# A change to a kernel

A Trainium2 kernel in raw Bass. Each change is traced through the code before it is run; then its result is given, and at the end why.

## The inputs

From the reference program:

~~~python
kernel_name = 'mk_lm_tower_d1_tok_ids768_r4_43e9fb'
~~~

The reference program's inputs, by name, type and shape:

~~~text
x: int32 [64, 128]
L0_tok_weight: float32 [50257, 192]
L0_attn_gate1: float32 []
L0_attn_in_proj_w: float32 [1030, 192]
L0_attn_conv_w: float32 [640, 4]
L0_attn_conv_b: float32 [640]
L0_attn_dt_bias: float32 [6]
L0_attn_A_log: float32 [6]
L0_attn_D: float32 [6]
L0_attn_norm_w: float32 [384]
L0_attn_out_proj_w: float32 [192, 384]
L0_ffn_Wsc: float32 [192, 4]
L0_ffn_bsc: float32 [4]
L0_ffn_W1c: float32 [4, 192, 768]
L0_ffn_b1c: float32 [4, 768]
L0_ffn_W2c: float32 [4, 768, 192]
L0_ffn_b2c: float32 [4, 192]
L0_ffn_Wsu: float32 [192, 4]
L0_ffn_bsu: float32 [4]
L0_ffn_W1u: float32 [4, 192, 768]
L0_ffn_b1u: float32 [4, 768]
L0_ffn_W2u: float32 [4, 768, 192]
L0_ffn_b2u: float32 [4, 192]
~~~

## The kernel

This version passes the check below. Parts that the changes do not touch are left out, as marked.

~~~python
from contextlib import ExitStack
import concourse.bass as bass
from concourse import mybir
F32 = mybir.dt.float32
I32 = mybir.dt.int32
BF16 = mybir.dt.bfloat16
ALU = mybir.AluOpType
ACT = mybir.ActivationFunctionType
AX = mybir.AxisListType
ds = bass.ds
P = 128
SEQS, L = 64, 128
NT = SEQS * L
D = 192
DB = D - P
GS = 4
NG = SEQS // GS
# ... lines 18 to 23 left out
F = 768
FC = F // P
FH = F // 2
# ... lines 27 to 42 stand in the diff
MAGIC = 12582912.0
QMAX, QEPS, LNEPS = 127.0, 1e-8, 1e-5
NO_SLOT = 40000.0
STEPS = dict(quant=4, clip=4, tap=10, dt0=1, soft=12, ssd=4, h1=2, pick1=1, pick2=11, find=6)
def wait(eng, sem, value):
    if not (isinstance(value, int) and value <= 0):
        eng.wait_ge(sem, value)
def wait_apart(eng, sem, value, marks):
    if not (isinstance(value, int) and value <= 0):
        eng.wait_ge(sem, value)
        if not isinstance(value, int):
            eng.sem_inc(marks, 1)
class Chain:
    def __init__(self, eng, sem, turn, steps):
        self.eng, self.sem, self.base, self.steps, self.n = eng, sem, turn * steps, steps, 0
    def __call__(self, ins, marks=None):
        self.n += 1
        ins.then_inc(self.sem, 1)
        if marks is None:
            self.eng.wait_ge(self.sem, self.base + self.n)
        else:
            wait_apart(self.eng, self.sem, self.base + self.n, marks)
    def end(self):
# ... lines 66 to 82 left out
def build(nc, A, out):
    with ExitStack() as ctx:
        def sb(name, shape, dt=F32, c=ctx):
            return c.enter_context(nc.sbuf_tensor(name, shape, dt))
        def sem(name):
            return ctx.enter_context(nc.semaphore(name))
        def bank(name):
            return ctx.enter_context(nc.psum_tensor(name, [P, 512], F32))
        hr_dram = nc.dram_tensor("hr_dram", [NT + P, 2 * D], F32, kind="Internal").ap()
        list_c = nc.dram_tensor("list_c", [NLIST, 1], I32, kind="Internal").ap()
        list_u = nc.dram_tensor("list_u", [NLIST, 1], I32, kind="Internal").ap()
        out_rows = out.rearrange("b l c -> (b l) c")
        ident = sb("ident", [P, P])
# ... lines 96 to 107 left out
        ohu = sb("ohu", [P, SEQS, NE])
        acc = sb("acc", [P, GS + 1, NE])
        w1a = sb("w1a", [P, NE * F])
# ... lines 111 to 122 stand in the diff
        cw, cb = sb("cw", [P, XT, TAPS], c=a), sb("cb", [P, XT], c=a)
        wo = sb("wo", [P, ZT, D], c=a)
        nw, dskip = sb("nw", [P, ZT], c=a), sb("dskip", [P, ZT], c=a)
# ... lines 126 to 163 left out
        w1a_u = sb("w1a_u", [P, NE * F])
        w1b_u = sb("w1b_u", [P, NE * FH])
        w2s_u = sb("w2s_u", [P, NE * FC * D])
        b1s_u, b2s_u = sb("b1s_u", [P, NE * FC]), sb("b2s_u", [P, NE * D])
        key, cmp_, eqk = sb("key", [P, NE, SEQS]), sb("cmp_", [P, NE, SEQS]), sb("eqk", [P, NE, SEQS])
        scn, tmp = sb("scn", [P, NE, SEQS]), sb("tmp", [P, NE, SEQS])
        thr, cand, tot, step, need = (sb(n, [P, NE]) for n in ("thr", "cand", "tot", "step", "need"))
        zero = sb("zero", [P, SEQS])
# ... lines 172 to 187 stand in the diff
        PFC, OUTC = 0, 128
        s_ids, s_wa, s_wc, s_wu, s_fill = sem("token_ids"), sem("weights_a"), sem("weights_c"), sem("weights_u"), sem("lists_filled")
        s_const, s_prep, s_pe_, s_sig = sem("constants"), sem("prepared"), sem("exp_a_log"), sem("exp_gate")
        s_idx = sem("gather_index")
        s_gath = [sem(f"gathered{p}") for p in range(2)]
        s_ve, s_rstd, s_xn, s_hx = sem("var1"), sem("rstd1_s"), sem("xn_s"), sem("hx_s")
        s_tr1, s_xt = sem("transposed1"), sem("xt_s")
        s_mm, s_ci, s_cv, s_xbc, s_z = sem("projected"), sem("conv_started"), sem("conv_done"), sem("xbc_s"), sem("z_s")
        s_zc = sem("z_copied")
        s_nm2, s_nr2 = sem("mean_times_rstd"), sem("shift2_s")
        s_dab, s_u, s_dt = sem("dt_abs"), sem("dt_exp"), sem("dt_s")
        s_side, s_sdc, s_sdt = sem("side_products"), sem("side_copied"), sem("side_transposed")
        s_sl, s_sg, s_e, s_cx, s_xd, s_m, s_yp, s_yd, s_y2 = (sem(n) for n in (
            "seg_left", "seg_sums", "decays", "cb_and_x", "xd_s", "mixed", "y_product", "y_read", "y_gated"))
        s_sq, s_ms, s_rs, s_o, s_h1, s_ve2, s_rstd2, s_xn2 = (sem(n) for n in (
            "y_squared", "mean_square", "rms", "out_product", "h1_s", "var2", "rstd2_s", "xn2_s"))
        s_tr2, s_x2t, s_d, s_el, s_oh, s_pf, s_dest = (sem(n) for n in (
            "transposed2", "x2t_s", "logits", "router_exp", "one_hot", "prefixes", "dest_s"))
        s_st = [sem(f"stored{p}") for p in range(2)]
        s_sc = [sem(f"listed{p}") for p in range(2)]
        c_pool = sem("pool_chain")
        ch = {n: sem(f"chain_{n}") for n in STEPS}
        s_cmp, s_cnt, s_tab, s_slot = sem("compared"), sem("counted"), sem("tiles_listed"), sem("slots_found")
        s_s4 = sem("slot_copied")
        s_su = [sem(f"listed_u{p}") for p in range(2)]
        s_dts, s_free = sem("dt_values"), sem("stage_a_done")
        marks_dve, marks_pe, marks_pool, marks_act, marks_sp = (
            sem(f"marks_{n}") for n in ("dve", "pe", "pool", "act", "sp"))
        c_setup, c_find = sem("chain_setup"), sem("chain_lists")
        block = ctx.enter_context(nc.Block())
# ... lines 218 to 240 stand in the diff
        def load_expert(eng, e, to, names, done):
            w1a_, w1b_, w2_ = to
            w1, w2 = (A[n] for n in names)
            eng.dma_start(w1a_[:, ds(e * F, F)], w1[ds(e, 1), 0:P, :].rearrange("e p f -> p (e f)")).then_inc(done, 16)
            for n in range(2):
                eng.dma_start(w1b_[n * DB:(n + 1) * DB, ds(e * FH, FH)],
# ... lines 247 to 270 stand in the diff
            for dst_, src in (
                (win_a[:, :], A["w_in"][0:P, :]), (win_b[:, :], A["w_in"][P:D, :]),
# ... lines 273 to 281 left out
            ):
                sp.dma_start(dst_, src).then_inc(s_wa, 16)
            sp.wait_ge(s_const, 1)
            sp.dma_start(list_u.rearrange("(p n) o -> p (n o)", p=P), fill[:, :]).then_inc(s_fill, 16)
            sp.dma_start(hr_dram[NT:NT + P, :], zrow[:, :]).then_inc(s_fill, 16)
            sp.wait_ge(s_xn, 1)
            load_biases(sp, (b1s, b2s), ("b1c", "b2c"), s_wc)
            for e in range(NE):
                load_expert(sp, e, (w1a, w1b, w2s), ("w1c", "w2c"), s_wc)
            def body(i, u):
                g = stages(i, u)[3]
                if g is not None:
# ... lines 294 to 301 stand in the diff
            def link(ins):
                chain[0] += 1
                ins.then_inc(c_pool, 1)
                pool.wait_ge(c_pool, chain[0])
# ... lines 306 to 318 left out
            for s_ in (s_oh, s_el, s_dest, s_x2t, s_d, *s_st):
                pool.sem_inc(s_, CREDIT)
# ... lines 321 to 323 left out
            def gather(g, u):
# ... lines 325 to 328 left out
                for j in range(GS):
                    nc.gpsimd.indirect_dma_start(
                        out=gath[:, p, j, :], out_offset=None, in_=A["table"][:, :],
                        in_offset=bass.IndirectOffsetOnAxis(ap=gidx[:, p, j:j + 1], axis=0)).then_inc(s_gath[p], 16)
            def body(i, u):
# ... lines 334 to 357 left out
                if g1 is not None:
                    wait_apart(pool, s_ve, g1 + 1, marks_pool)
                    nc.gpsimd.tensor_tensor(rstd1[:, u % 2, :], ve1[:, u % 2, :], neghalf[:, :], ALU.pow).then_inc(s_rstd, 1)
                    first = isinstance(g1, int) and g1 == 0
# ... lines 362 to 388 left out
                if g5 is not None:
                    p = u % 2
                    wait_apart(pool, s_dest, CREDIT + g5 + 1, marks_pool)
                    for j in range(GS):
                        nc.gpsimd.indirect_dma_start(
                            out=list_c[:, :], out_offset=bass.IndirectOffsetOnAxis(ap=desti[:, p, j:j + 1], axis=0),
                            in_=toki[:, p, j:j + 1], in_offset=None).then_inc(s_sc[p], 16)
            gather(0, 0)
            for p in range(2):
                half = slice(p * (P // 2), (p + 1) * (P // 2))
                nc.gpsimd.dma_start(list_c.rearrange("(p n) o -> p (n o)", p=P)[half, :], fill[half, :]).then_inc(s_sc[p], 16)
            for p in range(2):
                pool.wait_ge(s_sc[p], FILLED)
            pool.wait_ge(s_fill, 32)
            pipeline(pool, body)
            def list_dropped(i, p, half):
                g = 2 * i + p
                if half == 0:
                    wait_apart(pool, s_su[p], 64 * i, marks_pool)
                    nc.gpsimd.tensor_copy(slot4[:, p, :], slot_u[:, ds(GS * g, GS)])
                    nc.gpsimd.tensor_copy(tok4[:, p, :], tok[:, ds(GS * g, GS)]).then_inc(s_s4, 1)
                    wait_apart(pool, s_s4, g + 1, marks_pool)
                for j in range(GS // 2 * half, GS // 2 * (half + 1)):
                    nc.gpsimd.indirect_dma_start(
# ... lines 413 to 477 stand in the diff
            nc.scalar.activation(nega[:, :], nega[:, :], ACT.Exp).then_inc(s_pe_, 1)
            nc.scalar.activation(gate[:, :], gate[:, :], ACT.Exp, scale=-1.0).then_inc(s_sig, 1)
            def body(i, u):
# ... lines 481 to 511 left out
                def from_tp(g, k, half):
                    rows = (P, DB)[half]
# ... lines 514 to 561 left out
                if g4 is not None:
                    p = (u + 1) % 2
                    act.wait_ge(s_nr2, g4 + 1)
                    for j in range(GS):
                        last = nc.scalar.activation(hr[:, p, j, D:2 * D], hr[:, p, j, 0:D], ACT.Identity,
# ... lines 567 to 612 stand in the diff
            pe.wait_ge(s_const, 1)
            pe.wait_ge(s_wa, n_wa)
            pe.wait_ge(s_prep, 1)
            def body(i, u):
# ... lines 617 to 693 left out
                def out_product(q):
                    if g4 is None:
                        return
                    wait(pe, s_h1, 2 * g4 + q)
                    if q == 0:
                        pe.wait_ge(s_ms, g4 + 1)
                        wait(pe, s_dab, cap(g4 + 3))
                        if not (isinstance(g4, int) and g4 < 1):
                            pe.wait_ge(s_d, CREDIT + g4)
                    for j in range(2):
                        for c in range(ZT):
                            last = mmul(misc[:, OUTC + j * D:OUTC + (j + 1) * D],
                                        ybuf[:, (u + 1) % 2, c, (2 * q + j) * L:(2 * q + j + 1) * L],
                                        wo[:, c, :], start=(c == 0), stop=(c == ZT - 1))
                    last.then_inc(s_o, 1)
                def to_tp(g, k, half):
                    if g is None:
                        return
                    rows, c0 = (P, DB)[half], half * P
# ... lines 713 to 766 left out
                prefixes()
                y(3)
# ... lines 769 to 827 stand in the diff
            ts, tt, stt = v.tensor_scalar, v.tensor_tensor, v.scalar_tensor_tensor
            n_setup = [0]
            def link(ins):
                n_setup[0] += 1
                ins.then_inc(c_setup, 1)
                dve.wait_ge(c_setup, n_setup[0])
# ... lines 834 to 838 left out
            ts(nega[:, :], nega[:, :], -1.0, None, ALU.mult).then_inc(s_prep, 1)
# ... lines 840 to 1058 left out
            def link(ins):
                nf[0] += 1
                ins.then_inc(c_find, 1)
                dve.wait_ge(c_find, nf[0])
            dve.wait_ge(s_dest, CREDIT + NG)
            dve.sem_inc(s_cmp, 1)
            link(v.tensor_copy(trow[:, 0, :], iota[:, :]))
            dve.wait_ge(s_cnt, 1)
            def turn_table(m, counts):
                link(tt(lst[:, 0, :], counts, base_e[:, :], ALU.subtract))
                link(ts(lst[:, 1, :], lst[:, 0, :], float(TL - 1), 1.0 / TL, ALU.add, ALU.mult))
                link(ts(lst[:, 1, :], lst[:, 1, :], 0.5 - 0.5 / TL, MAGIC, ALU.subtract, ALU.add))
                link(ts(lst[:, 1, :], lst[:, 1, :], MAGIC, None, ALU.subtract))
                link(ts(lst[:, 1, 0:1], lst[:, 1, 0:1], 1.0, None, ALU.max))
                link(v.tensor_copy(lst[:, 2, 0:1], lst[:, 1, 0:1]))
# ... lines 1074 to 1080 stand in the diff
                    link(ts(r[:, 3, :], r[:, 0, :], lst[:, 2, e:e + 1], None, ALU.is_ge))
                    tt(r[:, 2, :], r[:, 2, :], r[:, 3, :], ALU.add)
                    link(stt(out=r[:, 1, :], in0=r[:, 3, :], scalar=lst[:, 3, e:e + 1], in1=r[:, 1, :],
# ... lines 1084 to 1111 stand in the diff
            confb = conf[:, :].unsqueeze(1).broadcast_to([P, NE, SEQS])
            eb = lambda t_: t_[:, :].unsqueeze(2).broadcast_to([P, NE, SEQS])
            link(tt(key[:, :, :], by_e(ohc), confb, ALU.mult))
            link(stt(out=key[:, :, :], in0=by_e(ohc), scalar=1.0, in1=key[:, :, :], op0=ALU.subtract, op1=ALU.add))
            cnt = lambda t_: t_[:, 0:NE * SEQS].rearrange("p (e b) -> p e b", e=NE)
            counts = cnt(misc)
            link(tt(cand[:, :], thr[:, :], step[:, :], ALU.add))
            tt(cnt(cnt_a), key[:, :, :], eb(cand), ALU.is_ge).then_inc(s_cmp, 1)
            def search(t):
                link = Chain(dve, ch["find"], t, STEPS["find"])
                dve.wait_ge(s_cnt, t + 2)
                link(v.tensor_reduce(tot[:, :], counts, AX.X, ALU.add))
                link(ts(tot[:, :], tot[:, :], float(CAP), None, ALU.is_ge))
                link(tt(tot[:, :], tot[:, :], step[:, :], ALU.mult))
                link(tt(thr[:, :], thr[:, :], tot[:, :], ALU.add))
                link(ts(step[:, :], step[:, :], 0.5, None, ALU.mult))
                link(tt(cand[:, :], thr[:, :], step[:, :], ALU.add))
                link.end()
                tt(cnt(cnt_a), key[:, :, :], eb(cand), ALU.is_ge).then_inc(s_cmp, 1)
            def above():
# ... lines 1132 to 1135 left out
            def at_threshold():
# ... lines 1137 to 1145 left out
            def dropped():
                dve.wait_ge(s_cnt, BITS + 4)
# ... lines 1148 to 1160 left out
                tt(cnt(cnt_a), scn[:, :, :], cmp_[:, :, :], ALU.subtract).then_inc(s_cmp, 1)
            def slots():
                dve.wait_ge(s_cnt, BITS + 5)
                link(tt(tmp[:, :, :], counts, cmp_[:, :, :], ALU.mult))
                link(v.tensor_reduce(slotf[:, :], tmp[:, :, :].rearrange("p e b -> p b e"), AX.X, ALU.add))
                link(ts(drop[:, :], drop[:, :], -NO_SLOT, NO_SLOT, ALU.mult, ALU.add))
# ... lines 1167 to 1211 stand in the diff
           L0_attn_A_log, L0_attn_D, L0_attn_norm_w, L0_attn_out_proj_w, L0_ffn_Wsc, L0_ffn_bsc, L0_ffn_W1c, L0_ffn_b1c,
           L0_ffn_W2c, L0_ffn_b2c, L0_ffn_Wsu, L0_ffn_bsu, L0_ffn_W1u, L0_ffn_b1u, L0_ffn_W2u, L0_ffn_b2u):
    import numpy as np
    import concourse.bacc as bacc
    from concourse.bass_utils import run_bass_kernel_spmd as run
    def rows(v):
# ... lines 1218 to 1221 left out
        return np.concatenate([block for _, block in parts], axis=1)
    def by_part(b):
        return np.asarray(b).reshape(NE * FC, P).T
    a = {
# ... lines 1226 to 1230 left out
        "w_dt": columns((R8, zeros((D, DTR))), (DTR, np.asarray(L0_attn_in_proj_w).T[:, PROJ - HEADS:]),
                        (DTR + HEADS, zeros((D, SW - DTR - HEADS)))),
        "w_sq": columns((R8, zeros((P, MSR))), (MSR, np.ones((P, 1), np.float32)), (DTR, zeros((P, SW - DTR)))),
        "side_c": np.stack([
            np.tile(np.concatenate([L0_ffn_bsc, L0_ffn_bsu, np.full(1, LNEPS, np.float32), L0_attn_dt_bias,
                                    zeros(SW - DTR - HEADS)]), GS),
# ... lines 1237 to 1243 stand in the diff
    }
    nc = bacc.Bacc("TRN2", target_bir_lowering=False, num_devices=1)
    arrays, args = {}, {}
# ... lines 1247 to 1254 left out
~~~

## The check

Each version is built for the chip and then run in the instruction-level simulator with its race detector on. The run must end, and the outputs must be finite and agree with the reference within bounds. A version can fail by a data race, a semaphore race, a deadlock, NaN or inf, wrong values, a read of memory that it has not written, or a refusal by the build. The simulator fills memory that was never written with NaN and refuses most reads of bytes that still belong to an earlier tile.

## Change 1, to the kernel above

~~~diff
--- before.py
+++ after.py
@@ -27,16 +27,18 @@
 NE = 4
 CAP = NT // NE
 LIST = NT
-NLIST = NE * LIST + P
+NLIST = NE * LIST + 2 * P
 DUMMY = NT
-UT = 4
+UT = 2
 TL = UT * P
-TT = (NT // TL + NE, (NT - CAP) // TL + NE)
-TS = NT // TL
+TT = tuple((n // TL + NE + 1) // 2 for n in (NT, NT - CAP))
+LEAST = (NT // (2 * TL), 1)
 BITS = 28
 R8, MSR, DTR = 0, 2 * NE, 2 * NE + 1
-SEARCH = BITS // UT
-LISTING = SEARCH + 2
+RANKS = 4
+PER = 3
+SEARCH = BITS // (2 * PER)
+LISTING = SEARCH + 3
 CREDIT = 1
 SW = 32
 FILLED = 16
@@ -111,12 +113,12 @@
         w1b = sb("w1b", [P, NE * FH])
         w2s = sb("w2s", [P, NE * FC * D])
         b1s, b2s = sb("b1s", [P, NE * FC]), sb("b2s", [P, NE * D])
-        turn_of = [sb(f"turn_of{m}", [1, 2, TT[m] + 1], I32) for m in range(2)]
+        turn_of = [sb(f"turn_of{m}", [1, 2, 2 * TT[m] + 2], I32) for m in range(2)]
         turns_n = [sb(f"turns_n{m}", [1, 1], I32) for m in range(2)]
         lst = sb("lst", [1, 4, NE])
-        trow = sb("trow", [1, 4, TT[0] + 1])
+        trow = sb("trow", [1, 4, 2 * TT[0] + 2])
         slot_u = sb("slot_u", [P, SEQS], I32)
-        iota = sb("iota", [1, TT[0] + 1])
+        iota = sb("iota", [1, 2 * TT[0] + 2])
         base_e = sb("base_e", [1, NE])
         a = ctx.enter_context(ExitStack())
         win_a, win_b = sb("win_a", [P, PROJ], c=a), sb("win_b", [DB, PROJ], c=a)
@@ -172,16 +174,15 @@
         drop = sb("drop", [P, SEQS])
         slotf = sb("slotf", [P, SEQS])
         slot4, tok4 = sb("slot4", [P, 2, GS], I32), sb("tok4", [P, 2, GS], I32)
-        ids = sb("ids", [P, UT, 1], I32)
-        xg = sb("xg", [P, UT, 2 * D])
-        og = sb("og", [P, UT, D])
-        w1a_t, w1b_t = sb("w1a_t", [P, F]), sb("w1b_t", [P, FH])
-        ids_s = sb("ids_s", [P, UT, 1], I32)
-        fx_a, fx_b = sb("fx_a", [P, 2, P]), sb("fx_b", [P, 2, P])
+        ids, ids_s = sb("ids", [P, 2, UT], I32), sb("ids_s", [P, 2, UT], I32)
+        xg = sb("xg", [P, 2, UT, 2 * D])
+        og = sb("og", [P, 2, UT, D])
+        w1a_t, w1b_t = sb("w1a_t", [P, 2, F]), sb("w1b_t", [P, 2, FH])
+        fx_a, fx_b = sb("fx_a", [P, TL]), sb("fx_b", [P, TL])
         NC = NE * SEQS + NE
         cnt_a, cnt_b, ones_b, lt_b = (sb(n, [P, w], BF16) for n, w in (("cnt_a", NC), ("cnt_b", NC), ("ones_b", P), ("lt_b", P)))
-        ht = sb("ht", [P, 2, F])
-        osb = sb("osb", [P, UT, D])
+        ht = sb("ht", [P, 2, FC, TL])
+        osb = sb("osb", [P, 2, UT, D])
         tp, mm0, mm1, sg0, sg1, cx, yb, misc = (bank(n) for n in ("tp", "mm0", "mm1", "sg0", "sg1", "cx", "yb", "misc"))
         mm = [mm0, mm1]
         hid, outp = ((mm0, mm1), (sg0, sg1)), (cx, yb)
@@ -218,23 +219,28 @@
         hr_by_seq = hr_dram[0:NT, :].rearrange("(b l) c -> l b c", l=L)
         n_wa = 16 * 18
         n_w = 16 * (2 + 4 * NE)
-        def of_both(name):
-            return [sem(f"{name}{m}") for m in range(2)]
-        f_w, f_c, f_t, f_x, f_m1, f_ge, f_m2, f_r, f_o = (of_both(n) for n in (
-            "turn_weights", "tile_ids_copied",
-            "tile_transposed", "tile_x", "tile_hidden_product", "tile_gelu", "tile_out_product", "tile_rest", "tile_out"))
-        f_id, f_g, f_s = ([[sem(f"{n}{m}_{u}") for u in range(UT)] for m in range(2)]
-                          for n in ("tile_ids", "tile_gathered", "tile_scattered"))
-        s_first = sem("first_mixture_done")
-        def turn(i, body):
-            for u in range(UT):
-                body(i, u, i * UT + u)
-        def turns(eng, m, body, start=1):
-            n = 2 + eng.value_load(turns_n[m][0:1, 0:1], min_val=0, max_val=TT[m] - 2)
+        f_w, f_t, f_x, f_m1, f_ge, f_m2, f_r, f_o = (sem(n) for n in (
+            "unit_weights", "unit_transposed", "unit_x", "unit_hidden_product", "unit_gelu", "tile_out_product",
+            "unit_rest", "tile_out"))
+        f_id, f_is, f_g, f_og, f_s = ([sem(f"{n}{v}") for v in range(2)] for n in (
+            "unit_ids", "unit_ids_kept", "unit_gathered", "unit_out_gathered", "unit_scattered"))
+        def turn_count(eng, m):
+            return LEAST[m] + eng.value_load(turns_n[m][0:1, 0:1], min_val=0, max_val=TT[m] - LEAST[m])
+        def turn(m, i, turn_, body):
+            for v in range(2):
+                body(m, i, v, turn_)
+        def turns(eng, m, start, before, body):
+            n = turn_count(eng, m)
             with eng.Fori(start, TT[m]) as i:
                 with eng.If(i < n):
-                    turn(i, body)
+                    turn(m, i, i if m == 0 else i + before, body)
             return n
+        def unit_back(m, i, v, before, lag):
+            if lag == 1 and v == 1:
+                return m, i, 0
+            if m == 1 and isinstance(i, int) and i == 0:
+                m, i = 0, before
+            return m, i - 1, (v - lag) % 2
         def load_biases(eng, to, names, done):
             for dst_, name in zip(to, names):
                 eng.dma_start(dst_[:, :], A[name]).then_inc(done, 16)
@@ -247,24 +253,37 @@
                               w1[ds(e, 1), P:D, n * FH:(n + 1) * FH].rearrange("e p f -> p (e f)")).then_inc(done, 16)
             eng.dma_start(w2_[:, ds(e * FC * D, FC * D)].rearrange("p (c n) -> p c n", c=FC),
                           w2[ds(e, 1), :, :].rearrange("e (c p) n -> p (e c) n", p=P)).then_inc(done, 16)
-        def experts_sp(sp, m):
-            sp.wait_ge(s_tab, m + 1)
-            if m == 0:
-                sp.wait_ge(s_fill, 32)
-                for p in range(2):
-                    sp.wait_ge(s_sc[p], FILLED + 64 * (NG // 2))
-            else:
-                for p in range(2):
-                    sp.wait_ge(s_su[p], 64 * (NG // 2))
-                sp.wait_ge(s_first, 1)
-            lists = (list_c, list_u)[m]
-            def body(i, u, t):
-                row = sp.value_load(turn_of[m][0:1, 0, ds(i, 1)], min_val=0, max_val=NLIST - TL)
-                wait_apart(sp, f_c[m], UT * (i - 1) + u + 1, marks_sp)
-                wait_apart(sp, f_g[m][u], 16 * (m + 1) * i, marks_sp)
-                sp.dma_start(ids[:, u, :], lists[ds(row + u * P, P), :]).then_inc(f_id[m][u], 16)
-            turn(0, body)
-            turns(sp, m, body)
+        def experts_sp(sp):
+            def lists_ready(m):
+                sp.wait_ge(s_tab, m + 1)
+                if m == 0:
+                    sp.wait_ge(s_fill, 32)
+                    for p in range(2):
+                        sp.wait_ge(s_sc[p], FILLED + 64 * (NG // 2))
+                else:
+                    for p in range(2):
+                        sp.wait_ge(s_su[p], 64 * (NG // 2))
+            def load_ids(to, m, i, v, done):
+                row = sp.value_load(turn_of[m][0:1, 0, ds(2 * i + v, 1)], min_val=0, max_val=NLIST - TL)
+                rows = (list_c, list_u)[m][ds(row, TL), :].rearrange("(p t) o -> p (t o)", t=UT)
+                sp.dma_start(to[:, v, :], rows).then_inc(done, 16)
+            before = [0]
+            def body(m, i, v, turn_):
+                wait_apart(sp, f_g[v], 16 * UT * turn_, marks_sp)
+                load_ids(ids, m, i, v, f_id[v])
+                if not (isinstance(turn_, int) and turn_ < 1):
+                    wait_apart(sp, f_s[v], 16 * UT * (turn_ - 1), marks_sp)
+                    bm, bi, bv = unit_back(m, i, v, before[0], 2)
+                    load_ids(ids_s, bm, bi, bv, f_is[v])
+            lists_ready(0)
+            turn(0, 0, 0, body)
+            before[0] = turns(sp, 0, 1, 0, body)
+            lists_ready(1)
+            turn(1, 0, before[0], body)
+            n = turns(sp, 1, 1, before[0], body)
+            for v in range(2):
+                wait_apart(sp, f_s[v], 16 * UT * (before[0] + n - 1), marks_sp)
+                load_ids(ids_s, 1, n - 1, v, f_is[v])
         @block.sync
         def _(sp):
             sp.dma_start(xids[:, 0:SEQS], A["x_t"]).then_inc(s_ids, 16)
@@ -294,8 +313,7 @@
                     sp.wait_ge(s_xn2, g + 1)
                     sp.dma_start(hr_by_seq[:, ds(GS * g, GS), :], hr[:, (u + 1) % 2, :, :]).then_inc(s_st[(u + 1) % 2], 16)
             pipeline(sp, body)
-            experts_sp(sp, 0)
-            experts_sp(sp, 1)
+            experts_sp(sp)
         @block.gpsimd
         def _(pool):
             chain = [0]
@@ -413,65 +431,79 @@
                         out=list_u[:, :], out_offset=bass.IndirectOffsetOnAxis(ap=slot4[:, p, j:j + 1], axis=0),
                         in_=tok4[:, p, j:j + 1], in_offset=None,
                         bounds_check=NE * LIST - 1, oob_is_err=False).then_inc(s_su[p], 16)
-            def experts(m):
-                def gather_tile(i, u, t):
-                    wait_apart(pool, f_id[m][u], 16 * (i + 1), marks_pool)
-                    wait_apart(pool, f_r[m], t - UT + 1, marks_pool)
-                    wait_apart(pool, f_t[m], t - UT + 1, marks_pool)
+            before = [0]
+            def gather_unit(m, i, v, turn_):
+                unit = 2 * turn_ + v
+                wait_apart(pool, f_id[v], 16 * (turn_ + 1), marks_pool)
+                if m == 0 or isinstance(i, int):
+                    wait_apart(pool, f_r, unit - 1, marks_pool)
+                wait_apart(pool, f_t, unit - 1, marks_pool)
+                for t in range(UT):
                     nc.gpsimd.indirect_dma_start(
-                        out=xg[:, u, :], out_offset=None, in_=hr_dram[:, :],
-                        in_offset=bass.IndirectOffsetOnAxis(ap=ids[:, u, :], axis=0)).then_inc(f_g[m][u], 16)
-                    if m == 1:
-                        nc.gpsimd.indirect_dma_start(
-                            out=og[:, u, :], out_offset=None, in_=out_rows,
-                            in_offset=bass.IndirectOffsetOnAxis(ap=ids[:, u, :], axis=0),
-                            bounds_check=NT - 1, oob_is_err=False).then_inc(f_g[m][u], 16)
-                def scatter_tile(u, t):
-                    wait_apart(pool, f_o[m], t + 1, marks_pool)
-                    wait_apart(pool, f_c[m], t + 1, marks_pool)
+                        out=xg[:, v, t, :], out_offset=None, in_=hr_dram[:, :],
+                        in_offset=bass.IndirectOffsetOnAxis(ap=ids[:, v, t:t + 1], axis=0)).then_inc(f_g[v], 16)
+            def gather_out(v, turn_):
+                wait_apart(pool, f_is[v], 16 * (turn_ + 1), marks_pool)
+                wait_apart(pool, f_r, 2 * turn_ + v - 1, marks_pool)
+                for t in range(UT):
                     nc.gpsimd.indirect_dma_start(
-                        out=out_rows, out_offset=bass.IndirectOffsetOnAxis(ap=ids_s[:, u, :], axis=0),
-                        in_=osb[:, u, :], in_offset=None, bounds_check=NT - 1, oob_is_err=False).then_inc(f_s[m][u], 16)
-                def keep_numbers(u, t, i):
-                    wait_apart(pool, f_s[m][u], 16 * i, marks_pool)
-                    nc.gpsimd.tensor_copy(ids_s[:, u, :], ids[:, u, :]).then_inc(f_c[m], 1)
-                def body(i, u, t, between=None):
-                    if not (isinstance(t, int) and t < 1):
-                        keep_numbers((u - 1) % UT, t - 1, i if u else i - 1)
-                    gather_tile(i, u, t)
-                    if between is not None:
-                        between()
-                    if not (isinstance(t, int) and t < UT):
-                        scatter_tile(u, t - UT)
-                def listing_turn(i):
-                    for u in range(UT):
-                        body(i, u, i * UT + u, lambda: list_dropped(i - LISTING, u // 2, u % 2))
-                turn(0, body)
-                turn(1, body)
-                if m == 0:
-                    with pool.Fori(2, LISTING) as i:
-                        turn(i, body)
-                    wait_apart(pool, s_slot, 1, marks_pool)
-                    listing_turn(LISTING)
-                    with pool.Fori(LISTING + 1, TS) as i:
-                        listing_turn(i)
-                    n = turns(pool, m, body, TS)
-                    for g in range(TS - LISTING, NG // 2):
-                        for k in range(4):
-                            list_dropped(g, k // 2, k % 2)
-                else:
-                    n = turns(pool, m, body, 2)
-                keep_numbers(UT - 1, UT * n - 1, n - 1)
-                for u in range(UT):
-                    scatter_tile(u, (n - 1) * UT + u)
-                for u in range(UT):
-                    wait_apart(pool, f_s[m][u], 16 * n, marks_pool)
+                        out=og[:, v, t, :], out_offset=None, in_=out_rows,
+                        in_offset=bass.IndirectOffsetOnAxis(ap=ids_s[:, v, t:t + 1], axis=0),
+                        bounds_check=NT - 1, oob_is_err=False).then_inc(f_og[v], 16)
+            def scatter_unit(v, turn_):
+                wait_apart(pool, f_is[v], 16 * (turn_ + 1), marks_pool)
+                for t in range(UT):
+                    wait_apart(pool, f_o, UT * (2 * turn_ + v) + t + 1, marks_pool)
+                    nc.gpsimd.indirect_dma_start(
+                        out=out_rows, out_offset=bass.IndirectOffsetOnAxis(ap=ids_s[:, v, t:t + 1], axis=0),
+                        in_=osb[:, v, t, :], in_offset=None, bounds_check=NT - 1, oob_is_err=False).then_inc(f_s[v], 16)
+            def common_landed():
+                for v in range(2):
+                    wait_apart(pool, f_s[v], 16 * UT * before[0], marks_pool)
+            def body(m, i, v, turn_, between=None):
+                gather_unit(m, i, v, turn_)
+                if between is not None:
+                    between()
+                back = turn_ - 2 + v
+                if not (isinstance(back, int) and back < 0):
+                    scatter_unit(1 - v, back)
+            def listing(m, i, v, turn_):
+                def both():
+                    for half in range(2):
+                        list_dropped(i - LISTING, v, half)
+                body(m, i, v, turn_, both)
             for p in range(2):
                 wait_apart(pool, s_st[p], CREDIT + 16 * (NG // 2), marks_pool)
-            experts(0)
-            pool.sem_inc(s_first, 1)
+            pool.wait_ge(s_tab, 1)
+            turn(0, 0, 0, body)
+            turn(0, 1, 1, body)
+            with pool.Fori(2, LISTING) as i:
+                turn(0, i, i, body)
+            wait_apart(pool, s_slot, 1, marks_pool)
+            turn(0, LISTING, LISTING, listing)
+            with pool.Fori(LISTING + 1, LISTING + NG // 2) as i:
+                turn(0, i, i, listing)
+            before[0] = turns(pool, 0, LISTING + NG // 2, 0, body)
             pool.wait_ge(s_tab, 2)
-            experts(1)
+            turn(1, 0, before[0], body)
+            n1 = turn_count(pool, 1)
+            with pool.Fori(1, TT[1]) as i:
+                with pool.If(i < n1):
+                    for v in range(2):
+                        gather_unit(1, i, v, i + before[0])
+                        scatter_unit(1 - v, i + before[0] - 2 + v)
+                        if v == 0:
+                            common_landed()
+                        gather_out(v, i + before[0] - 1)
+            n = before[0] + n1
+            scatter_unit(1, n - 2)
+            common_landed()
+            gather_out(0, n - 1)
+            scatter_unit(0, n - 1)
+            gather_out(1, n - 1)
+            scatter_unit(1, n - 1)
+            for v in range(2):
+                wait_apart(pool, f_s[v], 16 * UT * n, marks_pool)
         @block.scalar
         def _(act):
             act.wait_ge(s_wa, n_wa)
@@ -567,46 +599,42 @@
                                                     bias=nm2[:, j:j + 1], scale=rstd2[:, j:j + 1])
                     last.then_inc(s_xn2, 1)
             pipeline(act, body)
-            def experts(m):
+            before = [0]
+            def copy_x(unit):
+                act.wait_ge(f_t, unit + 1)
+                nc.scalar.copy(fx_a[:, :], tp[:, 0:TL])
+                for n in range(2):
+                    last = nc.scalar.copy(fx_b[n * DB:(n + 1) * DB, :], tp[0:DB, TL:2 * TL])
+                last.then_inc(f_x, 1)
+            def gelus(m, i, v, unit):
                 b1_ = (b1s, b1s_u)[m]
-                def copy_x(T, u):
-                    act.wait_ge(f_t[m], T + 1)
-                    wait(act, f_m1[m], T - 1)
-                    nc.scalar.copy(fx_a[:, u % 2, :], tp[:, 0:P])
-                    for n in range(2):
-                        last = nc.scalar.copy(fx_b[n * DB:(n + 1) * DB, u % 2, :], tp[0:DB, P:2 * P])
-                    last.then_inc(f_x[m], 1)
-                def gelus(T, u, e):
-                    wait(act, f_m2[m], T - 1)
-                    wait_apart(act, f_m1[m], T + 1, marks_act)
-                    for k in range(FC):
-                        c = k % 3
-                        last = nc.scalar.activation(ht[:, u % 2, k * P:(k + 1) * P], hid[u % 2][k // 3][:, c * P:(c + 1) * P],
+                e = act.value_load(turn_of[m][0:1, 1, ds(2 * i + v, 1)], min_val=0, max_val=NE - 1)
+                for step, chunks in enumerate(((0, 1, 3, 4), (2, 5))):
+                    wait_apart(act, f_m1, 2 * unit + step + 1, marks_act)
+                    for k in chunks:
+                        n, c = k // 3, k % 3
+                        last = nc.scalar.activation(ht[:, v, k, :], hid[n][c // 2][:, c % 2 * TL:(c % 2 + 1) * TL],
                                                     ACT.Gelu, bias=b1_[:, ds(e * FC + k, 1)])
-                    last.then_inc(f_ge[m], 1)
-                def body(i, u, t):
-                    if not (isinstance(t, int) and t == 0):
-                        e = act.value_load(turn_of[m][0:1, 1, ds(i if u else i - 1, 1)], min_val=0, max_val=NE - 1)
-                    copy_x(t, u)
-                    if not (isinstance(t, int) and t == 0):
-                        gelus(t - 1, (u - 1) % UT, e)
-                turn(0, body)
-                if m == 0:
-                    load_biases(act, (b1s_u, b2s_u), ("b1u", "b2u"), s_wu)
-                    with act.Fori(1, NE + 1) as i:
-                        turn(i, body)
-                        load_expert(act, i - 1, (w1a_u, w1b_u, w2s_u), ("w1u", "w2u"), s_wu)
-                n = turns(act, m, body, NE + 1 if m == 0 else 1)
-                e = act.value_load(turn_of[m][0:1, 1, ds(n - 1, 1)], min_val=0, max_val=NE - 1)
-                gelus(UT * n - 1, UT - 1, e)
+                    last.then_inc(f_ge, 1)
+            def body(m, i, v, turn_):
+                unit = 2 * turn_ + v
+                if not (isinstance(unit, int) and unit < 1):
+                    gelus(*unit_back(m, i, v, before[0], 1), unit - 1)
+                copy_x(unit)
             act.wait_ge(s_free, 1)
             act.wait_ge(s_tab, 1)
             act.wait_ge(s_wc, n_w)
-            experts(0)
+            turn(0, 0, 0, body)
+            load_biases(act, (b1s_u, b2s_u), ("b1u", "b2u"), s_wu)
+            with act.Fori(1, NE + 1) as i:
+                turn(0, i, i, body)
+                load_expert(act, i - 1, (w1a_u, w1b_u, w2s_u), ("w1u", "w2u"), s_wu)
+            before[0] = turns(act, 0, NE + 1, 0, body)
+            act.wait_ge(s_tab, 2)
             act.wait_ge(s_wu, n_w)
-            act.wait_ge(s_tab, 2)
-            act.wait_ge(s_first, 1)
-            experts(1)
+            turn(1, 0, before[0], body)
+            n = turns(act, 1, 1, before[0], body)
+            gelus(1, n - 1, 1, 2 * (before[0] + n) - 1)
         @block.tensor
         def _(pe):
             mmul = nc.tensor.matmul
@@ -769,59 +797,79 @@
             pipeline(pe, body)
             pe.wait_ge(s_cmp, 1)
             mmul(yb[:, 0:NE], ones[:, :], acc[:, 0, :], start=True, stop=True).then_inc(s_cnt, 1)
-            def experts(m):
-                w2_ = (w2s, w2s_u)[m]
-                def transpose_x(i, u, T):
-                    pe.wait_ge(f_g[m][u], 16 * (m + 1) * (i + 1))
-                    wait(pe, f_x[m], T)
-                    nc.tensor.transpose(tp[:, 0:P], xg[:, u, D:D + P], ident[:, :])
-                    nc.tensor.transpose(tp[0:DB, P:2 * P], xg[:, u, D + P:2 * D], ident[:, :]).then_inc(f_t[m], 1)
-                def hidden_product(i, u, T):
-                    if u == 0:
-                        pe.wait_ge(f_w[m], i + 1)
-                    pe.wait_ge(f_x[m], T + 1)
-                    wait(pe, f_ge[m], T - 1)
-                    for c in range(3):
+            before = [0]
+            def transpose_x(v, turn_):
+                pe.wait_ge(f_g[v], 16 * UT * (turn_ + 1))
+                for t in range(UT):
+                    nc.tensor.transpose(tp[:, t * P:(t + 1) * P], xg[:, v, t, D:D + P], ident[:, :])
+                    last = nc.tensor.transpose(tp[0:DB, TL + t * P:TL + (t + 1) * P], xg[:, v, t, D + P:2 * D], ident[:, :])
+                last.then_inc(f_t, 1)
+            def hidden_product(m, v, unit, between):
+                pe.wait_ge(f_w, unit + 1 + m)
+                pe.wait_ge(f_x, unit + 1)
+                for step, cs in enumerate(((0, 1), (2,))):
+                    wait(pe, f_ge, 2 * unit - 1 + step)
+                    for c in cs:
+                        o = [hid[n][c // 2][:, c % 2 * TL:(c % 2 + 1) * TL] for n in range(2)]
                         for n in range(2):
-                            mmul(hid[u % 2][n][:, c * P:(c + 1) * P], w1a_t[:, (3 * n + c) * P:(3 * n + c + 1) * P],
-                                 fx_a[:, u % 2, :], start=True, stop=False)
+                            mmul(o[n], w1a_t[:, v, (3 * n + c) * P:(3 * n + c + 1) * P], fx_a[:, :], start=True, stop=False)
                         for n in range(2):
                             r = slice(n * DB, (n + 1) * DB)
-                            last = mmul(hid[u % 2][n][:, c * P:(c + 1) * P], w1b_t[r, c * P:(c + 1) * P],
-                                        fx_b[r, u % 2, :], start=False, stop=True)
-                    last.then_inc(f_m1[m], 1)
-                def out_product(i, u, T):
-                    e = pe.value_load(turn_of[m][0:1, 1, ds(i, 1)], min_val=0, max_val=NE - 1)
-                    pe.wait_ge(f_ge[m], T + 1)
-                    wait(pe, f_o[m], T - 1)
+                            last = mmul(o[n], w1b_t[r, v, c * P:(c + 1) * P], fx_b[r, :], start=False, stop=True)
+                    last.then_inc(f_m1, 1)
+                    if step == 0:
+                        between()
+            def out_product(m, i, v, unit, between):
+                e = pe.value_load(turn_of[m][0:1, 1, ds(2 * i + v, 1)], min_val=0, max_val=NE - 1)
+                w2_ = (w2s, w2s_u)[m]
+                pe.wait_ge(f_ge, 2 * unit + 2)
+                for t in range(UT):
+                    wait(pe, f_o, UT * (unit - 1) + t + 1)
                     for k in range(FC):
-                        last = mmul(outp[u % 2][:, 0:D], ht[:, u % 2, k * P:(k + 1) * P],
+                        last = mmul(outp[t][:, 0:D], ht[:, v, k, t * P:(t + 1) * P],
                                     w2_[:, ds(e * (FC * D) + k * D, D)], start=(k == 0), stop=(k == FC - 1))
-                    last.then_inc(f_m2[m], 1)
-                    if m == 0:
-                        count(T)
-                def count(T):
-                    pe.wait_ge(s_cmp, T + 2)
-                    mmul(misc[:, 0:NC], ones_b[:, :], cnt_a[:, :], start=True, stop=False)
-                    mmul(misc[:, 0:NC], lt_b[:, :], cnt_b[:, :], start=False, stop=True).then_inc(s_cnt, 1)
-                def body(i, u, t):
-                    transpose_x(i, u, t)
-                    if not (isinstance(t, int) and t < 1):
-                        hidden_product(i if u else i - 1, (u - 1) % UT, t - 1)
-                    if not (isinstance(t, int) and t < 2):
-                        out_product(i if u > 1 else i - 1, (u - 2) % UT, t - 2)
-                turn(0, body)
-                n = turns(pe, m, body)
-                hidden_product(n - 1, UT - 1, UT * n - 1)
-                for u in (UT - 2, UT - 1):
-                    out_product(n - 1, u, UT * (n - 1) + u)
+                        if t == 0 and k == FC // 2 - 1:
+                            between()
+                    last.then_inc(f_m2, 1)
+            def count(n):
+                pe.wait_ge(s_cmp, n + 2)
+                mmul(misc[:, 0:NC], ones_b[:, :], cnt_a[:, :], start=True, stop=False)
+                mmul(misc[:, 0:NC], lt_b[:, :], cnt_b[:, :], start=False, stop=True).then_inc(s_cnt, 1)
+            def body(m, i, v, turn_, counts=(None, None, None)):
+                unit = 2 * turn_ + v
+                def counted(n):
+                    return lambda: None if counts[n] is None else count(counts[n])
+                if not (isinstance(unit, int) and unit < 1):
+                    bm, bi, bv = unit_back(m, i, v, before[0], 1)
+                    hidden_product(bm, bv, unit - 1, counted(0))
+                transpose_x(v, turn_)
+                if not (isinstance(unit, int) and unit < 2):
+                    bm, bi, bv = unit_back(m, i, v, before[0], 2)
+                    out_product(bm, bi, bv, unit - 2, counted(1))
+                else:
+                    counted(1)()
+                counted(2)()
+            def searching(m, i, v, turn_):
+                first = PER * (2 * i + v - 1)
+                body(m, i, v, turn_, [None if isinstance(n, int) and not 0 <= n < BITS + RANKS else n
+                                      for n in range(first, first + PER)] if isinstance(first, int)
+                     else [first + n for n in range(PER)])
             pe.wait_ge(s_wc, n_w)
             pe.wait_ge(s_tab, 1)
-            experts(0)
+            turn(0, 0, 0, searching)
+            turn(0, 1, 1, searching)
+            with pe.Fori(2, SEARCH + 1) as i:
+                turn(0, i, i, searching)
+            turn(0, SEARCH + 1, SEARCH + 1, searching)
+            before[0] = turns(pe, 0, SEARCH + 2, 0, body)
             pe.wait_ge(s_tab, 2)
             pe.wait_ge(s_wu, n_w)
-            pe.wait_ge(s_first, 1)
-            experts(1)
+            turn(1, 0, before[0], body)
+            n = turns(pe, 1, 1, before[0], body)
+            end = 2 * (before[0] + n)
+            hidden_product(1, 1, end - 1, lambda: None)
+            for v in range(2):
+                out_product(1, n - 1, v, end - 2 + v, lambda: None)
         @block.vector
         def _(dve):
             v = nc.vector
@@ -1074,7 +1122,7 @@
                 for e in range(1, NE):
                     link(tt(lst[:, 2, e:e + 1], lst[:, 2, e - 1:e], lst[:, 1, e:e + 1], ALU.add))
                 link(ts(lst[:, 3, :], lst[:, 1, :], -float(TL), float(LIST), ALU.mult, ALU.add))
-                r = trow[:, :, 0:TT[m] + 1]
+                r = trow[:, :, 0:2 * TT[m] + 2]
                 link(ts(r[:, 1, :], r[:, 0, :], float(TL), None, ALU.mult))
                 link(v.memset(r[:, 2, :], 0.0))
                 for e in range(NE - 1):
@@ -1084,28 +1132,32 @@
                              op0=ALU.mult, op1=ALU.add))
                 v.tensor_copy(turn_of[m][:, 0, :], r[:, 1, :])
                 v.tensor_copy(turn_of[m][:, 1, :], r[:, 2, :])
-                ts(turns_n[m][:, :], lst[:, 2, NE - 1:NE], 2.0, -2.0, ALU.max, ALU.add).then_inc(s_tab, 1)
+                link(ts(lst[:, 0, 0:1], lst[:, 2, NE - 1:NE], 1.0, 0.5, ALU.add, ALU.mult))
+                link(ts(lst[:, 0, 0:1], lst[:, 0, 0:1], 0.25, MAGIC, ALU.subtract, ALU.add))
+                ts(turns_n[m][:, :], lst[:, 0, 0:1], MAGIC, float(LEAST[m]), ALU.subtract, ALU.subtract).then_inc(s_tab, 1)
             turn_table(0, yb[0:1, 0:NE])
             for p in range(2):
                 dve.wait_ge(s_st[p], CREDIT + 16 * (NG // 2))
                 dve.wait_ge(s_sc[p], FILLED + 64 * (NG // 2))
             dve.wait_ge(s_gath[0], 64 * (NG // 2 + 1))
             dve.sem_inc(s_free, 1)
-            def turn_weights(m, i):
+            before = [0]
+            def unit_weights(m, i, v, unit):
                 w1a_, w1b_ = ((w1a, w1b), (w1a_u, w1b_u))[m]
-                e = dve.value_load(turn_of[m][0:1, 1, ds(i, 1)], min_val=0, max_val=NE - 1)
-                wait(dve, f_m1[m], UT * i)
-                v.tensor_copy(w1a_t[:, :], w1a_[:, ds(e * F, F)])
-                v.tensor_copy(w1b_t[:, :], w1b_[:, ds(e * FH, FH)]).then_inc(f_w[m], 1)
+                e = dve.value_load(turn_of[m][0:1, 1, ds(2 * i + v, 1)], min_val=0, max_val=NE - 1)
+                wait(dve, f_m1, 2 * (unit - 1))
+                v_ = nc.vector
+                v_.tensor_copy(w1a_t[:, v, :], w1a_[:, ds(e * F, F)])
+                v_.tensor_copy(w1b_t[:, v, :], w1b_[:, ds(e * FH, FH)]).then_inc(f_w, 1)
             dve.wait_ge(s_tab, 1)
             dve.wait_ge(s_wc, n_w)
-            turn_weights(0, 0)
+            unit_weights(0, 0, 0, 0)
             v.memset(cnt_a[:, :], 0.0)
             v.memset(cnt_b[:, :], 0.0)
             v.memset(ones_b[:, :], 1.0)
             v.tensor_copy(lt_b[:, :], lt[:, :])
             v.memset(zero[:, :], 0.0)
-            v.memset(og[:, :, :], 0.0)
+            v.memset(og[:, :, :, :], 0.0)
             link(v.memset(step[:, :], 1.0))
             link(v.memset(thr[:, :], 0.0))
             by_e = lambda t_: t_[:, :, :].rearrange("p b e -> p e b")
@@ -1167,45 +1219,58 @@
                 link(tt(slotf[:, :], slotf[:, :], drop[:, :], ALU.add))
                 v.tensor_copy(slot_u[:, :], slotf[:, :]).then_inc(s_slot, 1)
                 turn_table(1, misc[0:1, NE * SEQS:NC])
-                dve.sem_inc(s_cmp, 1)
-            def experts(m):
-                b2_ = (b2s, b2s_u)[m]
-                def body(i, u, t):
-                    rest = xg[:, u, 0:D] if m == 0 else og[:, u, :]
-                    e = dve.value_load(turn_of[m][0:1, 1, ds(i, 1)], min_val=0, max_val=NE - 1)
-                    dve.wait_ge(f_g[m][u], 16 * (m + 1) * (i + 1))
-                    wait(dve, f_s[m][u], 16 * i)
-                    tt(osb[:, u, :], rest, b2_[:, ds(e * D, D)], ALU.add).then_inc(f_r[m], 1)
-                    if u == 2:
-                        turn_weights(m, i + 1)
-                    dve.wait_ge(f_r[m], t + 1)
-                    dve.wait_ge(f_m2[m], t + 1)
-                    tt(osb[:, u, :], outp[u % 2][:, 0:D], osb[:, u, :], ALU.add).then_inc(f_o[m], 1)
-                def searching(i, u, t):
-                    body(i, u, t)
-                    search(t)
-                def ranking(i, u, t):
-                    body(i, u, t)
-                    (above, at_threshold, dropped, slots)[u]()
-                def passing(i, u, t):
-                    body(i, u, t)
-                    dve.sem_inc(s_cmp, 1)
-                if m == 1:
-                    turn_weights(1, 0)
+            def rest(m, i, v, turn_):
+                e = dve.value_load(turn_of[m][0:1, 1, ds(2 * i + v, 1)], min_val=0, max_val=NE - 1)
                 if m == 0:
-                    turn(0, searching)
-                    with dve.Fori(1, SEARCH) as i:
-                        turn(i, searching)
-                    turn(SEARCH, ranking)
-                    turns(dve, m, passing, SEARCH + 1)
+                    dve.wait_ge(f_g[v], 16 * UT * (turn_ + 1))
                 else:
-                    turn(0, body)
-                    turns(dve, m, body)
-            experts(0)
+                    dve.wait_ge(f_og[v], 16 * UT * (i + 1))
+                wait(dve, f_s[v], 16 * UT * turn_)
+                tt(osb[:, v, :, :], xg[:, v, :, 0:D] if m == 0 else og[:, v, :, :],
+                   (b2s, b2s_u)[m][:, ds(e * D, D)].unsqueeze(1).broadcast_to([P, UT, D]), ALU.add).then_inc(f_r, 1)
+            def finish_tiles(v, unit):
+                dve.wait_ge(f_r, unit + 1)
+                for t in range(UT):
+                    dve.wait_ge(f_m2, UT * unit + t + 1)
+                    tt(osb[:, v, t, :], outp[t][:, 0:D], osb[:, v, t, :], ALU.add).then_inc(f_o, 1)
+            def search_step(n):
+                if not isinstance(n, int) or n < BITS:
+                    search(n)
+                elif n < BITS + RANKS:
+                    (above, at_threshold, dropped, slots)[n - BITS]()
+            def common(m, i, v, turn_, first=None):
+                unit = 2 * turn_ + v
+                if first is not None:
+                    search_step(first)
+                rest(m, i, v, turn_)
+                unit_weights(m, i if v == 0 else i + 1, 1 - v, unit + 1)
+                if first is not None:
+                    search_step(first + 1)
+                if not (isinstance(unit, int) and unit < 1):
+                    finish_tiles(1 - v, unit - 1)
+                if first is not None:
+                    search_step(first + 2)
+            def searching(m, i, v, turn_):
+                common(m, i, v, turn_, PER * (2 * i + v))
+            def unique(m, i, v, turn_):
+                unit = 2 * turn_ + v
+                if v == 0 and isinstance(i, int):
+                    wait_apart(dve, f_w, unit + 1, marks_dve)
+                    unit_weights(m, i, v, unit)
+                unit_weights(m, i if v == 0 else i + 1, 1 - v, unit + 1)
+                finish_tiles(1 - v, unit - 1)
+                rest(m, i, v, turn_)
+            turn(0, 0, 0, searching)
+            with dve.Fori(1, SEARCH) as i:
+                turn(0, i, i, searching)
+            turn(0, SEARCH, SEARCH, searching)
+            turn(0, SEARCH + 1, SEARCH + 1, searching)
+            before[0] = turns(dve, 0, SEARCH + 2, 0, common)
             dve.wait_ge(s_tab, 2)
             dve.wait_ge(s_wu, n_w)
-            dve.wait_ge(s_first, 1)
-            experts(1)
+            turn(1, 0, before[0], unique)
+            n = turns(dve, 1, 1, before[0], unique)
+            finish_tiles(1, 2 * (before[0] + n) - 1)
 _INS = ["x_t", "table", "w_in", "conv_w", "conv_b", "a_log", "d_skip", "norm_w", "gate", "w_out",
         "w_route", "w_dt", "w_sq", "side_c", "w4", "iota", "base_e", "w1c", "w2c", "b1c", "b2c", "w1u", "w2u", "b1u", "b2u"]
 def kernel(x, L0_tok_weight, L0_attn_gate1, L0_attn_in_proj_w, L0_attn_conv_w, L0_attn_conv_b, L0_attn_dt_bias,
@@ -1237,7 +1302,7 @@
             np.tile(np.concatenate([np.ones(MSR, np.float32), np.full(1, 1.0 / INNER, np.float32),
                                     np.ones(SW - DTR, np.float32)]), GS)], axis=1),
         "w4": np.broadcast_to(np.arange(NE, 0, -1, dtype=np.float32), (P, NE)),
-        "iota": np.arange(TT[0] + 1, dtype=np.float32).reshape(1, TT[0] + 1),
+        "iota": np.arange(2 * TT[0] + 2, dtype=np.float32).reshape(1, 2 * TT[0] + 2),
         "base_e": (np.arange(NE) * LIST).astype(np.float32).reshape(1, NE),
         "w1c": L0_ffn_W1c, "w2c": L0_ffn_W2c, "b1c": by_part(L0_ffn_b1c), "b2c": rows(L0_ffn_b2c),
         "w1u": L0_ffn_W1u, "w2u": L0_ffn_W2u, "b1u": by_part(L0_ffn_b1u), "b2u": rows(L0_ffn_b2u),
~~~

### Trace

1. Hunks in order.
- Constants: `UT` 4→2, `TL`=256, `TT`=(18,14), `LEAST`=(16,1), `PER`=3, `SEARCH`=28//6=4, `LISTING`=7, `NLIST` gains `P`.
- Turn tables widen to `2 * TT[m] + 2`.
- `ids`, `ids_s`, `xg`, `og`, `osb`, `w1a_t`, `w1b_t` get a slot `v`; `fx_a`, `fx_b` become one `[P, TL]` slot; `ht` is `[P, 2, FC, TL]`.
- Semaphores `f_*` are shared by both mixtures; `s_first` and `f_c` go; `f_is`, `f_og` come.
- SP loads `ids` and `ids_s` by DMA.
- Pool: `gather_unit`, `gather_out`, `scatter_unit`, `common_landed`.
- ACT: `gelus` in two steps, then `copy_x`.
- PE: `hid[n][c // 2]`, `outp[t]`, three counts per unit.
- DVE: turn count, `unit_weights`, `rest`, `finish_tiles`, `unique`; host `iota` widens.

2. Counts. At most 32+3 units give 18 turns = `TT[0]`; at least 32 give 16. For a total U, (U+1)·0.5−0.25 rounds to ceil(U/2): U=32 gives 16.25→16, U=33 gives 16.75→17. Pool's listing loop ends at `LISTING + NG // 2`=15, below 16. A spare unit index 2n starts at row at most 3·8192+8192=32768, and `NLIST - TL`=32768 admits it. Mixture 1 has at least 6144/256=24 units, 12 turns.

3. Search pairing. DVE step n runs in unit n//3 and waits `s_cnt >= n + 2`. PE `count(n)` runs in unit n//3+1, waits `s_cmp >= n + 2` and raises `s_cnt` to n+2. The loop `Fori(2, SEARCH + 1)` covers units 4..9, counts 9..26; turn 5 gives 27..29, then 30, 31 and None. DVE turn 4 gives steps 24..29, turn 5 gives 30, 31. `slots` is step 31 and waits `BITS + 5`=33=31+2. The counts agree.

4. Is there a cycle between DVE unit d and PE unit d+1? DVE runs step(3d), rest(d), weights(d+1), step(3d+1), finish(d−1), step(3d+2). PE runs hidden(d) with count(3d) after its first step, transpose(d+1), out(d−1) with count(3d+1) in the middle, count(3d+2). Weights(d+1) waits `f_m1 >= 2d`, hidden(d−1), from the previous PE unit. Hidden(d) waits `f_w >= d+1`, raised in DVE unit d−1. Out(d−1) waits `f_o` of unit d−2, from DVE unit d−1. Finish(d−1) follows count(3d+1), which needs only step(3d). Gather(d+1) waits `f_r >= d` and `f_t >= d`, both from earlier units. Every edge points backwards.

5. `tp` and `fx`. `wait(pe, f_x[m], T)` left `transpose_x`. Does transpose(u) overwrite `tp` under copy_x(u−1)? `hidden_product(unit - 1)` comes first with `pe.wait_ge(f_x, unit + 1)`, that is f_x ≥ u. Closed. Single-slot `fx`: copy_x(u) follows gelus(u−1), whose second wait is `f_m1 >= 2(u-1)+2`, the last read of `fx` by hidden(u−1).

6. PSUM banks. Step 0 writes mm0 and sg0 (c=0,1, 512 columns each), step 1 writes mm1 and sg1. Gelu chunks (0,1,3,4) read mm0, sg0; (2,5) read mm1, sg1. Hidden(u) step 0 waits `f_ge >= 2u-1`, step 1 waits 2u: the matching gelus of u−1. The Trainium skill, "PSUM — Partial Sum Buffer", warns that different row tiles may not share a bank at once; the two `w1b_t[r]` halves go to n=0 and n=1, different banks. Each `start=True` for c=1 follows the `stop` of c=0 in that bank. `outp[t]` reuse waits `f_o >= 2(u-1)+t+1`, finish(u−1) tile t.

7. `ht`. `wait(act, f_m2[m], T - 1)` is gone. Gelus(u) writes slot v, last read by out(u−2). PE order is hidden(u−1), transpose(u), out(u−2), hidden(u). Gelus(u) waits `f_m1 >= 2u+1`, raised by a matmul of hidden(u). The same PSUM page states matmuls start and complete in program order, so out(u−2) is finished. In the tail, gelus(end−1) waits on hidden(end−1), issued after out(end−3).

8. `ids` and `ids_s`. SP turn T waits `f_g[v] >= 32T`, all gathers of turn T−1, before overwriting `ids`. `ids_s` for turn T−1 waits `f_s[v] >= 32(T-1)`, scatters through T−2. Pool scatters (v=1, turn T−2) in body(T,0) and (v=0, turn T−1) in body(T,1). SP body(T,1) waits for scatter(1,T−2), issued in pool body(T,0); of SP's loads of turn T, that scatter needs only `ids` (T,0). Load number k of `f_is[v]` is turn k−1, so `16 * (turn_ + 1)` matches. The next load on `f_id` or `f_is` needs a consumer's completion, so no other increment meets the wait. At m=1, i=0, `unit_back` yields (0, n0−1, v).

9. `xg` and `osb`. Gather(u) waits `f_r >= u-1`, rest(u−2), for m=0 and for the integer i=0 of m=1; later turns read `xg` only on PE (`f_t`). Rest(T,v) waits `f_s[v] >= 32T`, the scatter of T−1. DVE rest(T,1) needs scatter(1,T−1) from pool body(T+1,0); that gather needs `f_t >= 2T+1` and `f_r >= 2T+1`, and the scatter needs finish(2T−1) from DVE unit 2T. All come before DVE unit 2T+1.

10. The mixture seam, N=2·n0. `common` at unit N−1 calls weights(0, n0, slot 0), the spare copy: `f_w`=N+1. `unique` waits `f_w >= N+1`, then rewrites slot 0: N+2. Hidden(N) waits `unit + 1 + m`=N+2. Hidden(N−1) has bm=0 and waits N. In `common`, unit u finishes u−1, so `unique` unit N finishes N−1 with none skipped. The spare copy at unit N−1 waits `f_m1 >= 2(N-1)`, hidden(N−2), the last reader of slot 0.

11. `out_rows` without `s_first`. Rest(1,0,0) needs gather_out(0,n0), in pool loop i=1, v=0: gather_unit(N+2), scatter(1,n0−1), `common_landed`, gather_out. Scatter(0,n0−1) was issued in turn(1,0), v=1. `common_landed` waits `f_s[v] >= 32·n0`, all mixture-0 scatters; no mixture-1 scatter is issued before the first such wait. Scatter(1,n0−1) needs finish(N−1), which precedes rest(N) on DVE and needs out(N−1) in PE unit N+1; that needs weights(N), gather(N+1) and finish(N−2), all earlier. `gather_out` waits `f_is[0] >= 16(n0+1)`, SP turn n0+1, needing `f_s[0] >= 32·n0`, issued. No cycle.

12. Steady mixture 1. DVE unit u: weights(u+1), finish(u−1), rest(u). Pool (T,0): scatter(1,T−2), gather_out(0,T−1); (T,1): scatter(0,T−1), gather_out(1,T−1). Rest(1,T−1) needs gather_out(1,T−1), behind scatter(0,T−1), which needs finish(2T−2), just before it on DVE. That finish needs PE unit 2T, hidden(2T−1), whose weights came in DVE unit 2T−2. `og` reuse waits `f_r >= 2·turn+v-1`. `f_og[v]` counts 32 per i, matching `16 * UT * (i + 1)`. Indirect gathers and scatters on `out_rows` overlap on different tokens, since each dropped token holds one slot in `list_u`. The `og` memset precedes, on DVE, the increments that pool waits on. The tail issues scatter(1,n−2), gather_out(0), scatter(0), gather_out(1), scatter(1), each after the DVE step it needs.

13. Space. `ht` grows from 6 to 12 KiB, the `w1*_t` pair from 4.5 to 9 KiB: 10.5 KiB more. Most allocations are left out, so no total can be formed. Register pressure from `before[0]` also cannot be read from the printed lines.

14. No fault was found on the printed lines. The riskiest new accesses are gelus writing `ht` without an `f_m2` wait, closed by `wait_apart(act, f_m1, 2 * unit + step + 1, ...)` with PE completion order, and the first `gather_out` of `out_rows`, closed by `common_landed()`. Space and registers remain open. The forecast is a pass.

Verdict before the run: it passes the check (chance of passing: 57 in 100).

### Result

The version passed the check. It also gave the right result on a Trainium2 chip.

## Why change 1 passed

A near version failed with a data race:

~~~text
RaceCondition: Single-core race (core 0)
WRITE(w1a_t) without proper synchronization with prior op WRITE(w1a_t) which is DVE instruction #2267, but this WRITE is only synchronized with DVE instructions through #2265.
Prior Instruction I-10211 : DVE TensorCopy out=[dt.float32@w1a_t_set:[[1536, 128], [1, 768]]] in=[dt.float32@w1a_set:R[DVE_tmp_10216][[3072, 128], [1, 768]]] 
Current Instruction I-10258 : DVE TensorCopy out=[dt.float32@w1a_t_set:[[1536, 128], [1, 768]]] in=[dt.float32@w1a_u_set:R[DVE_tmp_10263][[3072, 128], [1, 768]]] 
~~~

From that version to this one:

~~~diff
--- before.py
+++ after.py
@@ -1256,4 +1256,5 @@
                 unit = 2 * turn_ + v
                 if v == 0 and isinstance(i, int):
+                    wait_apart(dve, f_w, unit + 1, marks_dve)
                     unit_weights(m, i, v, unit)
                 unit_weights(m, i if v == 0 else i + 1, 1 - v, unit + 1)
~~~

The weakest place is the seam between the two mixtures, with N = 2·n0 units in mixture 0. In its last unit, N−1, `common` calls `unit_weights(m, i if v == 0 else i + 1, 1 - v, unit + 1)` for a spare unit and copies from `w1a` into slot 0 of `w1a_t`, raising `f_w` to N+1. The first `unique` unit then rewrites slot 0 from `w1a_u`. The wait inside `unit_weights`, `f_m1 >= 2 * (unit - 1)`, has the same value 2(N−1) in both calls, so it orders neither write against the other.

`wait_apart(dve, f_w, unit + 1, marks_dve)` waits for N+1, the increment on the spare `w1b_t` copy that follows the `w1a_t` copy. Without it the near version raced: I-10211 writes `w1a_t` from `w1a`, I-10258 writes it from `w1a_u`, and DVE was synchronized only through #2265, short of #2267.

The rule comes from the message: two DVE writes to the same bytes need a wait or an explicit drain between them. The Trainium skill, "VectorE: DVE Perf Modes", measures same-engine staleness for read-after-write only; whether the near version would harm a chip run is not run. PE's `unit + 1 + m` = N+2 then selects the second copy.

The trace in hindsight. The forecast was right. Step 10 decided it: it counted the spare copy to N+1, the wait `f_w >= N+1` and the rewrite to N+2, without naming the write-after-write hazard this wait closes. Step 14 ranked `ht` and `gather_out` riskiest instead.

Step 2 is false in "Mixture 1 has at least 6144/256=24 units, 12 turns": `NT - CAP` sizes `TT[1]`, the most turns, and `LEAST` = (16, 1) lets mixture 1 run a single turn. In that case the pool tail, not the "pool loop i=1" of step 11, issues the first `common_landed` and `gather_out`, in the same order. Step 2 also ties its row bound to the wrong index: the last index that SP loads is 2n−1, whose row is at most 32768. Entry 2n can hold 33024 (32 units in the last expert and the forced one in expert 0), but only its expert number is read. The verdict rests on neither slip. The scatter order of step 12 recounts correctly, but that step rested on left-out lines of `dropped` for "each dropped token holds one slot". The build settles the space and register doubts of step 13, and the simulator run with its race detector on settles, for these inputs, the overlap on `out_rows`.

To carry over. When a prefetching pipeline runs across a phase boundary, look for a spare prefetch that the next phase overwrites in the same slot. Check that a wait or an explicit drain covers the first write before the second is issued, even when both are on DVE.
